# A change to a kernel

A Trainium2 kernel in raw Bass. Each change is traced through the code before it is run; then its result is given, and at the end why.

## The inputs

From the reference program:

~~~python
kernel_name = 'mk_conv_seq_d2_conv_nchw256_e588f0'
~~~

The reference program's inputs, by name, type and shape:

~~~text
x: float32 [8, 256, 128, 128]
L0_conv_pw1_w: float32 [256, 256]
L0_conv_pw1_b: float32 [256]
L0_conv_fc1_w: float32 [512, 256]
L0_conv_fc1_b: float32 [512]
L0_conv_fc2_w: float32 [256, 512]
L0_conv_fc2_b: float32 [256]
L0_conv_off_w: float32 [6, 256]
L0_conv_off_b: float32 [6]
L0_conv_dw3: float32 [256, 1, 3, 3]
L0_conv_dw5: float32 [256, 1, 5, 5]
L0_conv_dw7: float32 [256, 1, 7, 7]
L0_conv_pw_w: float32 [256, 768]
L0_conv_pw_b: float32 [256]
L1_conv_w_in: float32 [16, 256]
L1_conv_w_out: float32 [256, 16]
~~~

## The kernel

This version passes the check below. Parts that the changes do not touch are left out, as marked.

~~~python
from contextlib import ExitStack
import numpy as np
import concourse.bass as bass
from concourse import mybir
F32 = mybir.dt.float32
F16 = mybir.dt.float16
ALU = mybir.AluOpType
ACT = mybir.ActivationFunctionType
AX = mybir.AxisListType
P = 128
B, C = 8, 256
KH = C // P
PIX = P * P
ROWS = 4
CHUNK = ROWS * P
NCH = P // ROWS
XSLOTS = 4
PAD = 3
YP = P + 2 * PAD
TAP_ROWS = [(0, 3), (-1, 3), (1, 3), (-2, 2), (2, 2), (-3, 1), (3, 1)]
TSLOTS = sum(k for _, k in TAP_ROWS)
TCOLS = TSLOTS * P
PERIOD = 8
VCH = 4
BL = 32
HALF = NCH // 2
CR = 4
NV = P // VCH
HID = 2 * C
M = 16
NBINS = 180
OUT3 = 3 * P
OHU = 16
NOH = P // OHU
PW_SCALE = 64.0
PW1_SCALE = 8.0
# ... lines 37 to 42 stand in the diff
        def sb(name, shape, dt=F32):
            return ctx.enter_context(nc.sbuf_tensor(name, shape, dt))
        def sem(name):
            return ctx.enter_context(nc.semaphore(name))
        names = ["w1T", "b1col", "fc1b", "fc2bB", "offT", "offbB", "pwT", "pwb", "winT",
                 "dft_fwd", "dft_c", "dft_s", "dft_ns", "inv_cs", "inv_nsc", "inv_c", "inv_ns",
                 "ident", "lower", "theta", "gain_lo", "gain_d", "high16", "band", "istap", "binrow", "centers"]
        k = {}
        for name in names:
            src = t[name]
            k[name] = sb("k_" + name, list(src.shape), F16 if name == "band" else F32)
        bias_hl = sb("bias_hl", [BL + 1, CHUNK], F16)
        w1h = sb("w1h", [P, KH, C], F16)
        w1l = sb("w1l", [P, KH, C], F16)
        ones16 = sb("ones16", [P, P], F16)
        ones = sb("ones", [P, P])
        wo16 = sb("wo16", [3 * M, C], F16)
        wol = sb("wol", [3 * M, C], F16)
        zeros16 = sb("zeros16", [1, NBINS], F16)
        arena = sb("arena", [P, 2 * P * YP], F16)
        hT = [arena[:, i * P * YP:(i + 1) * P * YP].rearrange("p (c y) -> p c y", y=YP) for i in range(2)]
        work2 = sb("work2", [P, 2 * 2 * TCOLS + 4 * OUT3 * 2], F16)
        gst0 = 4 * TCOLS
        gst = [work2[:, gst0 + 2 * OUT3 * s:gst0 + 2 * OUT3 * (s + 1)].bitcast(F32) for s in range(4)]
        MP = M * P
        f1 = work2[:, 0:4 * MP].bitcast(F32).rearrange("p (m c) -> p m c", m=M)
        mag_a = work2[:, 0:2 * MP].bitcast(F32)
        mag_b = work2[:, 2 * MP:4 * MP].bitcast(F32)
        gn = work2[:, 0:8 * P].bitcast(F32).rearrange("p (i u) -> p i u", i=4)
        bins = work2[0:1, 4 * MP:4 * MP + 14 * (NBINS + 2)].bitcast(F32).rearrange("p (i b) -> p i b", i=7)
        b1row = work2[0:BL + 1, 0:2 * CHUNK].bitcast(F32)
        b1h = work2[0:BL + 1, 2 * CHUNK:3 * CHUNK]
        woT = work2[0:3 * M, 3 * CHUNK:3 * CHUNK + 2 * C].bitcast(F32)
        G = ROWS * OUT3
# ... lines 77 to 85 left out
        assert t3 >= 2 * G and CR == 4
        FC = 2 * KH * HID
        fc1T = work3[:, 4 * MP:4 * MP + FC].bitcast(F32).rearrange("p (h o) -> p h o", h=KH)
        fc2T = work3[:, 4 * MP + FC:4 * MP + 2 * FC].bitcast(F32).rearrange("p (h o) -> p h o", h=HID // P)
        work5 = sb("work5", [P, 2 * OHU * NBINS], F16)
        onehot = [work5[:, i * OHU * NBINS:(i + 1) * OHU * NBINS].rearrange("p (u b) -> p u b", u=OHU) for i in range(2)]
        at = [0]
        def temp(*shape):
            size = int(np.prod(shape))
            a = work5[:, at[0]:at[0] + 2 * size].bitcast(F32)
            at[0] += 2 * size
            return a.rearrange("p (a b) -> p a b", a=shape[0]) if len(shape) == 2 else a
        hidb, g2b, pwm = temp(HID // P, P), temp(KH, P), temp(3, C)
        z, zm, gt, eq, zd = temp(C), temp(C), temp(C), temp(C), temp(P)
        assert at[0] <= 2 * OHU * NBINS
# ... lines 101 to 106 left out
        vbase = [sb(f"vbase{i}", [P, VCH, TSLOTS, PERIOD]) for i in range(2)]
        vsum = sb("vsum", [P, VCH, TSLOTS, PERIOD])
        vhl = [[sb(f"v{'hl'[h]}{i}", [P, VCH, TSLOTS, PERIOD], F16) for h in range(2)] for i in range(2)]
# ... lines 110 to 112 left out
        xs = sb("xs", [P, KH, NCH])
        relu_hi = sb("relu_hi", [P, NCH])
        xsum = sb("xsum", [P, KH])
        gap = sb("gap", [P, KH])
        hid_raw = sb("hid_raw", [P, HID // P])
        hid = sb("hid", [P, HID // P])
# ... lines 119 to 124 left out
        off = sb("off", [P, 6])
        offt = sb("offt", [P, 6])
        th = sb("th", [P, 6])
        s1p = sb("s1p", [P, 3])
        rs = sb("rs", [P, 3])
        rq = sb("rq", [P, 3])
        R = sb("R", [P, TSLOTS])
        shifts = sb("shifts", [P, TSLOTS, PERIOD])
        sc = sb("sc", [P, 3])
# ... lines 134 to 143 left out
        ps = [ctx.enter_context(nc.psum_tensor(f"ps{i}", [P, 512], F32)) for i in range(8)]
        g_dram = nc.dram_tensor("conv_out", [P, P, OUT3], F32, kind="Internal").ap()
        y_dram = nc.dram_tensor("block_out", [KH, P, PIX], F32, kind="Internal").ap()
# ... lines 147 to 151 left out
        xh_done = sem("xh_done")
# ... lines 153 to 155 left out
        fc_pe, fc_act, fc_dve = sem("fc_pe"), sem("fc_act"), sem("fc_dve")
# ... lines 157 to 181 left out
        VS = 3 * NV
# ... lines 183 to 329 left out
        def _(pool):
# ... lines 331 to 336 left out
            def phase_a(n):
# ... lines 338 to 340 left out
                with pool.Fori(0, NCH) as c:
                    for h in range(2):
                        if h == 0:
                            pool.wait_ge(hi_done, n * NCH + (c + 1))
                        else:
                            pool.wait_ge(lo_done, n * NCH + (c + 1 + C2))
                        pool.sem_inc(passed["pool"], 1)
                        pool.wait_ge(sum_step, n * SS + c * 2 + (1 + h))
                        PL.tensor_tensor(relu_lo[:, :].rearrange("p (y c) -> p y c", y=ROWS),
                                         relu_lo[:, :].rearrange("p (y c) -> p y c", y=ROWS),
                                         hT[h][:, :, bass.ds(c * ROWS + PAD, ROWS)].rearrange("p c y -> p y c"), ALU.add)\
                            .then_inc(sum_step, 1)
            def load_taps(n, c, i):
                pool.wait_ge(v_step, n * VS + c * 6 + (3 * i + 1))
                pool.sem_inc(passed["pool"], 1)
                pool.dma_start(vbase[i][:], t["taps"][:, bass.ds((c * 2 + i) * VCH, VCH), :, :]).then_inc(v_in[i], 16)
            def split_taps(n, c, i, more=True):
                step = n * VS + c * 6 + 3 * i
                if more:
                    load_taps(n, c + i, 1 - i)
                pool.wait_ge(v_in[i], n * (16 * NV // 2) + c * 16 + 16)
                pool.wait_ge(v_step, step + CS)
                pool.sem_inc(passed["pool"], 1)
                PL.tensor_tensor(vsum[:], vbase[i][:], shifts[:].unsqueeze(1).to_broadcast([P, VCH, TSLOTS, PERIOD]),
                                 ALU.add).then_inc(v_step, 1)
                pool.wait_ge(t_ready, n * P + c * (2 * VCH) + (i * VCH + CV - VCH))
                pool.wait_ge(v_step, step + CS + 1)
                pool.sem_inc(passed["pool"], 1)
                PL.tensor_copy(vhl[i][0][:], vsum[:]).then_inc(v_step, 1)
                pool.wait_ge(v_step, step + CS + 2)
                PL.tensor_tensor(vhl[i][1][:], vsum[:], vhl[i][0][:], ALU.subtract).then_inc(v_step, 1)
            def add_block(n, j, s):
                pool.wait_ge(mix_out, (n - 1) * NCH + j * 4 + (s + 1 + C2))
                pool.wait_ge(x_in[s], n * XI + j * 16 + (XI1 + 16))
# ... lines 375 to 381 stand in the diff
                with pool.Fori(0, J4 - 1) as j:
                    for i in range(2):
                        split_taps(n, j * 2 + (i + 1), 0)
                        split_taps(n, j * 2 + (i + 1), 1)
                        if mix:
                            add_block(n, j, 2 * i)
                            add_block(n, j, 2 * i + 1)
                split_taps(n, NV // 2 - 1, 0)
                split_taps(n, NV // 2 - 1, 1, more=False)
                if mix:
                    for s in range(4):
                        add_block(n, J4 - 1, s)
            def phase_d(n):
                with pool.Fori(0, J4) as j:
                    for s in range(4):
                        pool.wait_ge(gh_done, n * NCH + j * 4 + (s + 1))
                        PL.tensor_tensor(glo[s % 2], gl[s % 2], gh[s % 2], ALU.subtract).then_inc(glo_done, 1)
            phase_a(0)
            phase_c(0, False)
            phase_d(0)
            with pool.Fori(1, B) as n:
                phase_a(n)
                phase_c(n, True)
                phase_d(n)
            with pool.Fori(0, J4) as j:
                for s in range(4):
                    add_block(B, j, s)
        @block.scalar
        def _(act):
            S = nc.scalar
            for s in range(4):
                act.sem_inc(g_out[s], 16)
            for s in range(2):
                act.sem_inc(y_out[s], 16)
            act.sem_inc(ha_out, C2)
            act.sem_inc(conv_out, CR)
            act.sem_inc(mix_out, C2)
            act.wait_ge(consts_in, 16 * (len(names) + 2))
            S.copy(wo16[:, :], woT).then_inc(setup, 1)
            act.wait_ge(setup, SETUP)
            def flat(ap):
                return ap.rearrange("p m c -> p (m c)")
            def high_input(n, j, s):
                act.wait_ge(x_in[s], n * XI + j * 16 + 16)
                for h in range(KH):
                    ins = S.activation(xh[s % 2][:, h, :], xr[s][:, h, :], ACT.Identity,
                                       accum_out=xs[:, h, bass.ds(j * 4 + s, 1)])
                ins.then_inc(xh_done, 1)
            def relu_chunk(n, j, s):
                g = s % 2
                act.wait_ge(ha_ready, n * NCH + j * 4 + (s + 1))
                act.wait_ge(ha_out, n * NCH + j * 4 + (s + 1))
                S.activation(relu_out[:, g, :], ps[g][:, :], ACT.Relu, bias=k["b1col"][:, 1:2], scale=1.0 / PW1_SCALE,
                             accum_out=relu_hi[:, bass.ds(j * 4 + s, 1)]).then_inc(ha_out, 1)
                act.wait_ge(hb_ready, n * NCH + j * 4 + (s + 1 + CX))
                S.activation(
                    hT[0][:, :, bass.ds((j * 4 + s) * ROWS + PAD, ROWS)].rearrange("p c y -> p y c"),
                    ps[2 + g][:, :].rearrange("p (y c) -> p y c", y=ROWS), ACT.Relu).then_inc(hi_done, 1)
            def phase_a(n):
                with act.Fori(0, J4 - 1) as j:
                    for s in range(4):
                        relu_chunk(n, j, s)
                        high_input(n, j + (s + 2) // 4, (s + 2) % 4)
                for s in range(4):
                    relu_chunk(n, J4 - 1, s)
# ... lines 447 to 453 stand in the diff
                S.activation(th[:, 3:6], offt[:, 3:6], ACT.Tanh).then_inc(fc_act, 1)
            def mix_group(n, j, g):
                act.wait_ge(mix_ready, (n - 1) * NCH + j * 4 + (g + 1))
                act.wait_ge(y_out[g % 2], (n - 1) * YI + j * 32 + (YI // 2 + 16 * (g // 2 + 1)))
                for h in range(KH):
                    ins = S.copy(yst[g % 2][:, h, :], ps[4 + 2 * (g % 2) + h][:, :])
                ins.then_inc(mix_out, 1)
            def phase_c(n, mix):
                with act.Fori(0, J4) as j:
                    for g in range(4):
                        for s in range(4):
                            act.wait_ge(conv_ready, n * P + j * 16 + (4 * g + s + 1 + CR))
                            act.wait_ge(g_out[s], n * (16 * P // 4) + j * 64 + 16 * (g + 1))
                            S.copy(gst[s], ps[s][:, 0:OUT3]).then_inc(conv_out, 1)
                        if mix:
                            mix_group(n, j, g)
            def phase_d(n):
                act.wait_ge(g_early, n * 16 + 16)
                act.sem_inc(passed["act"], 1)
                with act.Fori(0, J4) as j:
                    for s in range(4):
                        g = s % 2
                        act.wait_ge(g_in[g], n * (16 * NCH // 2) + j * 32 + 16 * (s // 2 + 1))
                        act.wait_ge(pw_ready, n * NCH + j * 4 + (s + 1))
                        S.copy(gh[g], gl[g]).then_inc(gh_done, 1)
                        act.wait_ge(x_in[s], n * XI + j * 16 + (2 * XI1 + 16))
                        for h in range(KH):
                            S.activation(xr[s][:, h, :], xr[s][:, h, :], ACT.Identity,
                                         bias=k["pwb"][:, h:h + 1]).then_inc(xb_done, 1)
            def phase_e1(n):
                for g in range(0, 8, 2):
                    act.wait_ge(l_pe, n * LP + (g + 1))
                    S.copy(flat(f1[:, 2 * g:2 * g + 2, :]), ps[g % 4][:, :]).then_inc(l_act, 1)
                for g in range(4):
                    act.wait_ge(l_pe, n * LP + (9 + 2 * g))
                    S.copy(flat(f2[:, 0, 4 * g:4 * g + 4, :]), ps[4 + g % 2][:, :]).then_inc(l_act, 1)
            def magnitudes(n):
                act.wait_ge(l_act, n * LA + 8)
                act.wait_ge(l_pe, n * LP + 16)
                S.activation(mag_a, flat(f2[:, 0, :, :]), ACT.Square).then_inc(l_act, 1)
                act.wait_ge(l_dve, n * LD + 10)
                S.activation(mag_b, mag_a, ACT.Sqrt).then_inc(l_act, 1)
            def columns_back(n, g):
                act.wait_ge(l_pe, n * LP + (19 + g))
                S.copy(flat(f1[:, 2 * g:2 * g + 2, :]), ps[g % 4][:, :]).then_inc(l_act, 1)
            def rows_back(n):
                for g in range(4):
                    act.wait_ge(l_pe, n * LP + (27 + g))
                    S.copy(flat(enh_hl[:, 0, 4 * g:4 * g + 4, :]), ps[4 + g % 3][:, :]).then_inc(l_act, 1)
            high_input(0, 0, 0)
            high_input(0, 0, 1)
            phase_a(0)
            phase_b(0)
            phase_c(0, False)
            phase_d(0)
            phase_e1(0)
            with act.Fori(1, B) as n:
                high_input(n, 0, 0)
# ... lines 512 to 520 stand in the diff
                phase_d(n)
                phase_e1(n)
            magnitudes(B - 1)
            for g in range(8):
                columns_back(B - 1, g)
            rows_back(B - 1)
            with act.Fori(0, J4) as j:
                for g in range(4):
                    mix_group(B, j, g)
        @block.vector
        def _(dve):
            V = nc.vector
            dve.sem_inc(x_used, CX)
            dve.sem_inc(lo_done, C2)
            dve.sem_inc(t_ready, CV)
            dve.sem_inc(xp_out, C2)
            V.memset(ones[:, :], 1.0).then_inc(setup, 1)
            V.memset(ones16[:, :], 1.0).then_inc(setup, 1)
            V.memset(zeros16[:, :], 0.0).then_inc(setup, 1)
            V.memset(hp[:, :], 0.0).then_inc(setup, 1)
            V.memset(bias_hl[:, :], 0.0).then_inc(setup, 1)
            dve.wait_ge(setup, SETUP - 7)
            V.tensor_scalar(b1h, b1row, PW1_SCALE, None, ALU.mult).then_inc(setup, 1)
            V.tensor_scalar(w1h[:, :, :], k["w1T"][:], PW1_SCALE, None, ALU.mult).then_inc(setup, 1)
            dve.wait_ge(setup, SETUP - 5)
            V.tensor_copy(bias_hl[0:1, :], b1h[0:1, :]).then_inc(setup, 1)
            V.scalar_tensor_tensor(out=bias_hl[BL:BL + 1, :], in0=b1row[BL:BL + 1, :], scalar=PW1_SCALE,
                                   in1=b1h[BL:BL + 1, :], op0=ALU.mult, op1=ALU.subtract).then_inc(setup, 1)
            V.scalar_tensor_tensor(out=w1l[:, :, :], in0=k["w1T"][:], scalar=PW1_SCALE, in1=w1h[:, :, :],
                                   op0=ALU.mult, op1=ALU.subtract).then_inc(setup, 1)
            V.tensor_copy(wol[0:2 * M, :], wo16[0:2 * M, :]).then_inc(setup, 1)
            V.tensor_tensor(wol[2 * M:3 * M, :], woT[2 * M:3 * M, :], wo16[2 * M:3 * M, :], ALU.subtract)\
                .then_inc(setup, 1)
            def flat(ap):
# ... lines 555 to 561 left out
            def low_input(n, j, s):
                dve.wait_ge(xh_done, n * NCH + j * 4 + (s + 1))
# ... lines 564 to 584 left out
                        if i % 2 == 0:
                            histogram_piece(n - 1, jj, i // 2)
                        chunk(n, jj, i)
                for c in range(NCH // 2, NCH):
                    chunk(n, c // 8, c % 8, more=c < NCH - 2)
                    if c == HALF:
                        histogram_out(n - 1)
                    if c == HALF + 2:
                        smooth(n - 1)
                    if c == HALF + 3:
                        find_peaks(n - 1)
                    if c == HALF + 4:
                        candidates(n - 1)
                    if c == HALF + 5:
                        take_largest(n - 1, 0)
                    if c == HALF + 6:
                        take_largest(n - 1, 1)
                    if c == HALF + 7:
                        single_peak(n - 1)
                    if c == HALF + 10:
                        near_peak(n - 1, 0)
                    if c == HALF + 11:
                        near_peak(n - 1, 1)
                    if c == HALF + 12:
                        gain_map(n - 1)
                    if c >= HALF + 12:
                        apply_gain(n - 1, c - HALF - 12)
            def phase_b(n):
                steps = [0]
                def step(ins):
                    steps[0] += 1
                    ins.then_inc(fc_dve, 1)
                def fc(ins):
                    step(ins)
# ... lines 619 to 655 stand in the diff
                fc(V.tensor_reduce(zc[:, :], zd, AX.X, ALU.add))
                fc(V.tensor_scalar(gt, zm, zc[:, 0:1], None, ALU.is_gt))
                fc(V.tensor_scalar(eq, zm, zc[:, 0:1], None, ALU.is_equal))
                fc(V.tensor_tensor(eq, eq, k["lower"][:], ALU.mult))
# ... lines 660 to 668 stand in the diff
            def phase_c(n):
                dve.sem_inc(passed["dve"], 1)
                with dve.Fori(0, NV // 2) as c:
                    for i in range(2):
                        dve.wait_ge(v_step, n * VS + c * 6 + (3 * i + CS + 3))
                        for ci in range(VCH):
                            u = ci % CR
                            dve.wait_ge(conv_ready, n * P + c * (2 * VCH) + (i * VCH + ci + 1))
                            for h in range(2):
                                ins = V.tensor_tensor(
                                    toep[u][h].rearrange("p (t a r) -> p t a r", t=TSLOTS, r=PERIOD),
                                    vhl[i][h][:, ci, :, :].unsqueeze(2).to_broadcast([P, TSLOTS, P // PERIOD, PERIOD]),
                                    k["band"][:].rearrange("p (a r) -> p a r", r=PERIOD).unsqueeze(1)
                                    .to_broadcast([P, TSLOTS, P // PERIOD, PERIOD]), ALU.mult)
                            ins.then_inc(t_ready, 1)
            def phase_d(n):
                def block_sum(j, s):
                    g = s % 2
                    dve.wait_ge(pw_ready, n * NCH + j * 4 + (s + 1 + C2))
                    dve.wait_ge(xb_done, n * (KH * NCH) + j * 8 + KH * (s + 1))
                    dve.wait_ge(y_out[g], n * YI + j * 32 + 16 * (s // 2 + 1))
                    dve.wait_ge(xp_ready, n * NCH + j * 4 + (s + 1))
                    for h in range(KH):
                        ins = V.scalar_tensor_tensor(out=yst[g][:, h, :], in0=ps[2 * g + h][:, :], scalar=1.0 / (PW1_SCALE * PW_SCALE),
                                                     in1=xr[s][:, h, :], op0=ALU.mult, op1=ALU.add)
                    ins.then_inc(x_used, 1)
                def project_out(j, s):
                    dve.wait_ge(xp_ready, n * NCH + j * 4 + (s + 1 + C2))
                    V.tensor_copy(xproj[:, :, bass.ds((j * 4 + s) * ROWS, ROWS)].rearrange("p m y -> p y m"),
                                  ps[4 + s % 2][:, 0:ROWS * M].rearrange("p (y m) -> p y m", y=ROWS)).then_inc(xp_out, 1)
                block_sum(0, 0)
                with dve.Fori(0, J4 - 1) as j:
                    for s in range(4):
                        block_sum(j + (s + 1) // 4, (s + 1) % 4)
# ... lines 703 to 722 left out
            def magnitudes(n):
# ... lines 724 to 726 left out
                link(n, V.tensor_tensor(mag_b, flat(f2[:, 1, :, :]), flat(f2[:, 1, :, :]), ALU.mult))
                dve.wait_ge(l_act, n * LA + 9)
                link(n, V.tensor_tensor(mag_a, mag_a, mag_b, ALU.add))
                dve.wait_ge(l_act, n * LA + 10)
                link(n, V.tensor_reduce(mag[:, :], mag_b.rearrange("p (m u) -> p u m", m=M), AX.X, ALU.add))
                link(n, V.tensor_tensor(magm[:, :], mag[:, :], k["high16"][:], ALU.mult))
# ... lines 733 to 743 left out
            def smooth(n):
                dve.wait_ge(l_pe, n * LP + 17)
                link(n, V.tensor_copy(hp[:, 1:NBINS + 1], ps[5][0:1, 0:NBINS]))
                link(n, V.tensor_scalar(a_, hp[:, 0:N], 0.25, None, ALU.mult))
                link(n, V.scalar_tensor_tensor(out=b_, in0=hp[:, 1:N + 1], scalar=0.5, in1=a_, op0=ALU.mult, op1=ALU.add))
                link(n, V.scalar_tensor_tensor(out=es, in0=hp[:, 2:N + 2], scalar=0.25, in1=b_, op0=ALU.mult, op1=ALU.add))
                link(n, V.tensor_copy(e[:, 0:1], e[:, N:N + 1]))
                link(n, V.tensor_copy(e[:, N + 1:N + 2], e[:, 1:2]))
            def find_peaks(n):
                link(n, V.tensor_reduce(pc[:, 0:1], es, AX.X, ALU.add))
                link(n, V.tensor_scalar(pc[:, 1:2], pc[:, 0:1], 1.0 / N, None, ALU.mult))
# ... lines 755 to 757 left out
                link(n, V.tensor_tensor(p1, p1, a_, ALU.mult))
                link(n, V.tensor_tensor(p1, p1, b_, ALU.mult))
            def candidates(n):
                link(n, V.tensor_reduce(pc[:, 2:3], p1, AX.X, ALU.add))
                link(n, V.tensor_scalar(pc[:, 3:4], pc[:, 2:3], 0.5, None, ALU.is_lt))
                link(n, V.tensor_scalar(p1, p1, pc[:, 3:4], None, ALU.max))
                link(n, V.tensor_scalar(a_, p1, 1.0, BIG, ALU.subtract, ALU.mult))
                link(n, V.tensor_tensor(b_, p1, es, ALU.mult))
                link(n, V.tensor_tensor(msk, b_, a_, ALU.add))
            def take_largest(n, i):
                link(n, V.tensor_reduce(pc[:, 4 + i:5 + i], msk, AX.X, ALU.max))
                link(n, V.tensor_scalar(a_, msk, pc[:, 4 + i:5 + i], None, ALU.is_equal))
                link(n, V.scalar_tensor_tensor(out=key, in0=a_, scalar=-1000.0, in1=k["binrow"][:], op0=ALU.mult, op1=ALU.add))
                link(n, V.tensor_reduce(pc[:, 6 + i:7 + i], key, AX.X, ALU.min))
                link(n, V.tensor_scalar(oh1, key, pc[:, 6 + i:7 + i], None, ALU.is_equal))
                link(n, V.tensor_tensor(b_, oh1, k["centers"][:], ALU.mult))
                link(n, V.tensor_reduce(pc[:, 8 + i:9 + i], b_, AX.X, ALU.add))
                if i == 0:
                    link(n, V.scalar_tensor_tensor(out=msk, in0=oh1, scalar=-2.0 * BIG, in1=msk, op0=ALU.mult, op1=ALU.add))
            def single_peak(n):
                link(n, V.tensor_scalar(pc[:, 10:11], pc[:, 2:3], 1.5, None, ALU.is_gt))
                link(n, V.tensor_scalar(pc[:, 11:12], pc[:, 10:11], -1.0, 1.0, ALU.mult, ALU.add))
                link(n, V.tensor_tensor(pc[:, 12:13], pc[:, 8:9], pc[:, 11:12], ALU.mult))
                link(n, V.scalar_tensor_tensor(out=pc[:, 9:10], in0=pc[:, 9:10], scalar=pc[:, 10:11], in1=pc[:, 12:13],
                                               op0=ALU.mult, op1=ALU.add))
                assert done[0] == 51, done
            def near_peak(n, i):
# ... lines 785 to 788 left out
                link(n, V.scalar_tensor_tensor(out=gn[:, 3, :], in0=gn[:, 2, :], scalar=-1.0, in1=gn[:, 2, :],
                                               op0=ALU.mult, op1=ALU.max))
                link(n, V.tensor_scalar(gn[:, 2, :], gn[:, 3, :], -1.0, float(np.float32(np.pi)), ALU.mult, ALU.add))
                link(n, V.tensor_tensor(gn[:, 3, :], gn[:, 3, :], gn[:, 2, :], ALU.min))
                link(n, V.tensor_scalar(gn[:, i, :], gn[:, 3, :], float(np.float32(np.radians(15.0))), None, ALU.is_le))
            def gain_map(n):
                link(n, V.tensor_tensor(gn[:, 2, :], gn[:, 0, :], gn[:, 1, :], ALU.max))
                link(n, V.tensor_tensor(gn[:, 3, :], gn[:, 2, :], k["gain_d"][:], ALU.mult))
                link(n, V.tensor_tensor(gain[:, :], gn[:, 3, :], k["gain_lo"][:], ALU.add))
            def apply_gain(n, q):
                maps = f2[:, :, q * (M // 4):(q + 1) * (M // 4), :]
                st(n, V.tensor_tensor(maps, maps, gain[:, :].unsqueeze(1).unsqueeze(1).to_broadcast([P, 2, M // 4, P]),
                                      ALU.mult))
            def rows_back(n):
                assert done[0] == 69, done
# ... lines 804 to 807 left out
                assert done[0] == LD, done
# ... lines 809 to 846 left out
        def _(pe):
# ... lines 848 to 865 left out
            def chunk(n, jj, i):
                g = i % 2
                pe.wait_ge(xh_done, n * NCH + jj * 8 + (i + 1))
# ... lines 869 to 874 left out
                pe.sem_inc(passed["pe"], 1)
                for h in range(KH):
                    mm = T.matmul(ps[g][:, :], w1h[:, h, P:C], xl[g][:, h, :], start=False, stop=(h == KH - 1),
                                  skip_group_check=True)
                mm.then_inc(ha_ready, 1)
                pe.wait_ge(lo_done, n * NCH + jj * 8 + (i + 1))
                T.matmul(ps[2 + g][:, :], ones16[0:BL + 1, :], bias_hl[:, :], start=True, stop=False, skip_group_check=True)
                for r in range(ROWS):
                    for h in range(KH):
                        for part, w in ((xh, w1h), (xh, w1l), (xl, w1h)):
                            mm = T.matmul(ps[2 + g][:, r * P:(r + 1) * P], part[g][:, h, r * P:(r + 1) * P], w[:, h, 0:P],
                                          start=False, stop=(r == ROWS - 1 and h == KH - 1 and part is xl),
                                          skip_group_check=True)
                mm.then_inc(hb_ready, 1)
            def phase_a(n, enhance):
                if enhance:
                    for c in range(NCH):
                        chunk(n, c // 8, c % 8)
                        if c == 1:
                            pe.wait_ge(ms_done, (n - 1) * (2 * NOH) + 2)
                            start_histogram()
                        if c < HALF and c % 2:
                            histogram_piece(n - 1, c // 8, c % 8 // 2)
                        if c == HALF + 1:
                            histogram_sum(n - 1)
                        if c == HALF + 9:
                            spread_peaks(n - 1)
                else:
                    with pe.Fori(0, J4 // 2) as jj:
                        for i in range(8):
                            chunk(n, jj, i)
                pe.wait_ge(ha_out, n * NCH + (NCH + C2))
                pe.wait_ge(lo_done, n * NCH + (NCH + C2))
# ... lines 908 to 924 stand in the diff
                                      start=(h == 0), stop=(h == KH - 1))
# ... lines 926 to 939 stand in the diff
            def mix_group(n, j, g):
                i = g // 2
                pe.wait_ge(e_in[i], (n - 1) * (32 * J4) + j * 32 + 32)
                pe.wait_ge(mix_out, (n - 1) * NCH + j * 4 + (g + 1))
                for h in range(KH):
                    mm = T.matmul(ps[4 + 2 * (g % 2) + h][:, :], wol[:, h * P:(h + 1) * P],
                                  enh_in[i][:, (g % 2) * CHUNK:(g % 2 + 1) * CHUNK], start=True, stop=True)
                mm.then_inc(mix_ready, 1)
            def phase_c(n, mix):
                with pe.Fori(0, J4) as j:
                    for c in range(16):
                        u = c % CR
                        pe.wait_ge(t_ready, n * P + j * 16 + (c + 1 + CV))
                        pe.wait_ge(conv_out, n * P + j * 16 + (c + 1))
                        col = 0
                        for i, (dy, q) in enumerate(TAP_ROWS):
                            for hd, hw in ((0, 0), (0, 1), (1, 0)):
                                mm = T.matmul(ps[u][:, 0:q * P],
                                              hT[hd][:, bass.ds(j * 16 + c, 1), PAD + dy:PAD + dy + P].rearrange("p c y -> p (c y)"),
                                              toep[u][hw][:, col:col + q * P],
                                              start=(i == 0 and hd + hw == 0), stop=(i == len(TAP_ROWS) - 1 and hd == 1),
                                              skip_group_check=True)
                            col += q * P
                        mm.then_inc(conv_ready, 1)
                        if mix and c % 4 == 3:
                            mix_group(n, j, c // 4)
            def phase_d(n):
                def pointwise(j, s):
                    g = s % 2
                    pe.wait_ge(gh_done, n * NCH + j * 4 + (s + 1))
                    pe.wait_ge(x_used, n * XQ + j * 4 + (s + CX + 2 * NCH - 1))
                    parts = [a.rearrange("p (y q x) -> p q y x", y=ROWS, q=3) for a in (gh[g], glo[g])]
                    for i, (w, d) in enumerate(((pwh, 0), (pwl, 0), (pwh, 1))):
# ... lines 973 to 989 left out
                pe.wait_ge(fc_dve, n * FD + FD)
# ... lines 991 to 1012 left out
                    if g >= 2:
                        pe.wait_ge(l_act, n * LA + (5 + g - 2))
                    T.matmul(ps[4 + g % 2][:, :], k["dft_c"][:], re, start=True, stop=False)
                    T.matmul(ps[4 + g % 2][:, :], k["dft_s"][:], im, start=False, stop=True).then_inc(l_pe, 1)
                    if g >= 2:
                        pe.wait_ge(l_dve, n * LD + (5 + g - 2))
                    T.matmul(ps[6 + g % 2][:, :], k["dft_c"][:], im, start=True, stop=False)
                    T.matmul(ps[6 + g % 2][:, :], k["dft_ns"][:], re, start=False, stop=True).then_inc(l_pe, 1)
            def histogram_sum(n):
                pe.wait_ge(l_dve, n * LD + 13)
                pe.sem_inc(passed["pe"], 1)
                T.matmul(ps[5][0:1, 0:NBINS], ones[0:2, 0:1], h2[:, :], start=True, stop=True).then_inc(l_pe, 1)
            def spread_peaks(n):
                pe.wait_ge(l_dve, n * LD + 51)
                pe.sem_inc(passed["pe"], 1)
                T.matmul(ps[6][:, 0:2], ones[0:1, :], pc[:, 8:10], start=True, stop=True).then_inc(l_pe, 1)
            def columns_back(n, g):
                pe.wait_ge(l_dve, n * LD + (66 + g // 2))
                pe.sem_inc(passed["pe"], 1)
                if g >= 4:
                    pe.wait_ge(l_act, n * LA + (11 + g - 4))
                for i in range(2):
                    m = 2 * g + i
                    T.matmul(ps[g % 4][:, i * 2 * P:(i + 1) * 2 * P], f2[:, 0, m, :], k["inv_cs"][:], start=True, stop=False)
                    mm = T.matmul(ps[g % 4][:, i * 2 * P:(i + 1) * 2 * P], f2[:, 1, m, :], k["inv_nsc"][:], start=False, stop=True)
                mm.then_inc(l_pe, 1)
            def rows_back(n):
                pe.wait_ge(l_act, n * LA + 18)
                for g in range(4):
                    if g == 3:
                        pe.wait_ge(l_dve, n * LD + 70)
                    for i in range(4):
                        m = 4 * g + i
                        T.matmul(ps[4 + g % 3][:, i * P:(i + 1) * P], f1[:, m, 0:P], k["inv_c"][:], start=True, stop=False)
# ... lines 1047 to 1074 stand in the diff
                phase_e1(n)
            pe.wait_ge(ms_done, (B - 1) * (2 * NOH) + 2)
            start_histogram()
            with pe.Fori(0, NOH // 4) as jj:
                for i in range(4):
                    histogram_piece(B - 1, jj, i)
            histogram_sum(B - 1)
            spread_peaks(B - 1)
            for g in range(8):
                columns_back(B - 1, g)
            rows_back(B - 1)
            with pe.Fori(0, J4) as j:
                for g in range(4):
                    mix_group(B, j, g)
def geometry():
    f = np.float32
    pi = f(np.pi)
    dy, dx = np.meshgrid(np.arange(-P // 2, P // 2, dtype=f), np.arange(-P // 2, P // 2, dtype=f), indexing="ij")
    angle = np.arctan2(dy.astype(np.float64), dx)
    theta = (angle.astype(f) + pi).astype(f)
    high = np.sqrt(dy * dy + dx * dx) > f(0.3 * (P // 2))
    step = (np.arange(NBINS, dtype=f) / f(NBINS)).astype(f)
    edges = np.concatenate([pi * step, [pi]]).astype(f)
    folded = np.mod((angle + np.pi).astype(f), pi)
    bins = np.clip(np.searchsorted(edges, folded.reshape(-1), side="left") - 1, 0, NBINS - 1).reshape(P, P)
    order = (np.arange(P) + P // 2) % P
    theta, high, bins = (a[np.ix_(order, order)] for a in (theta, high, bins))
    onehot = (bins[:, :, None] == np.arange(NBINS)).astype(np.float16)
    lo = np.where(high, f(0.8), f(1.0)).astype(f)
    hi = np.where(high, f(1.2), f(1.0)).astype(f)
    return {"theta": theta, "gain_lo": lo, "gain_d": (hi - lo).astype(f), "high16": high.astype(f) / f(M),
            "onehot": onehot, "binrow": np.arange(NBINS, dtype=f)[None],
            "centers": ((edges[:-1] + edges[1:]) * f(0.5)).astype(f)[None]}
def tables():
# ... lines 1109 to 1116 left out
    out["istap"] = tap_rows([np.ones((P, 1, size, size), np.float32) for size in (7, 5, 3)])[:, 0]
# ... lines 1118 to 1121 left out
def tap_rows(dws):
    padded = []
    for dw in dws:
        size = dw.shape[-1]
        full = np.zeros((P, 2 * PAD + 1, PERIOD), np.float32)
# ... lines 1127 to 1130 left out
    index = (np.arange(P)[:, None] - np.arange(PERIOD)[None, :] + PAD) % PERIOD
    return np.ascontiguousarray(np.moveaxis(rows[:, :, index], 2, 0))
def kernel(**inputs):
# ... lines 1134 to 1139 left out
    arrays = {
        "x": a["x"].reshape(B, KH, P, PIX),
        "w1T": halves(a[L0 + "pw1_w"].T), "b1col": halves(a[L0 + "pw1_b"]),
        "b1row": np.tile(a[L0 + "pw1_b"][:P], (BL + 1, ROWS)),
        "fc1T": halves(a[L0 + "fc1_w"].T), "fc1b": halves(a[L0 + "fc1_b"]),
        "fc2T": halves(a[L0 + "fc2_w"].T), "fc2bB": np.tile(a[L0 + "fc2_b"][None], (P, 1)),
        "offT": halves(a[L0 + "off_w"][order].T), "offbB": np.tile(a[L0 + "off_b"][order][None], (P, 1)),
        "pwT": np.transpose(pw, (2, 1, 0)), "pwb": halves(a[L0 + "pw_b"]),
# ... lines 1148 to 1155 left out
    t["out"] = nc.dram_tensor("out", (B, KH, P, PIX), F32, kind="ExternalOutput").ap()
# ... lines 1157 to 1159 left out
~~~

## The check

Each version is built for the chip and then run in the instruction-level simulator with its race detector on. The run must end, and the outputs must be finite and agree with the reference within bounds. A version can fail by a data race, a semaphore race, a deadlock, NaN or inf, wrong values, a read of memory that it has not written, or a refusal by the build. The simulator fills memory that was never written with NaN and refuses most reads of bytes that still belong to an earlier tile.

## Change 1, to the kernel above

~~~diff
--- before.py
+++ after.py
@@ -37,6 +37,7 @@
 SATURATED = 16.63553
 XQ = 3 * NCH
 FD, FA = 37, 3
+OFFSETS, SHIFTS = 24, 31
 LP, LA, LD = 30, 22, 73
 def build(nc, t):
     with ExitStack() as ctx:
@@ -375,7 +376,7 @@
                 PL.tensor_tensor(yst[s % 2][:], yst[s % 2][:], xr[s][:], ALU.add).then_inc(x_used, 1)
             def phase_c(n, mix):
                 load_taps(n, 0, 0)
-                pool.wait_ge(fc_dve, n * FD + 13)
+                pool.wait_ge(fc_dve, n * FD + SHIFTS)
                 pool.sem_inc(passed["pool"], 1)
                 split_taps(n, 0, 0)
                 split_taps(n, 0, 1)
@@ -447,7 +448,7 @@
                     if s < 2:
                         high_input(n, J4 - 1, s + 2)
             def phase_b(n):
-                act.wait_ge(fc_dve, n * FD + 6)
+                act.wait_ge(fc_dve, n * FD + OFFSETS)
                 S.activation(offt[:, :], off[:, :], ACT.Tanh).then_inc(fc_act, 1)
                 act.wait_ge(fc_act, n * FA + 1)
                 S.activation(th[:, 0:3], offt[:, 0:3], ACT.Tanh, scale=0.5).then_inc(fc_act, 1)
@@ -512,9 +513,10 @@
                 high_input(n, 0, 1)
                 magnitudes(n - 1)
                 phase_a(n)
-                columns_back(n - 1, 0)
+                for g in range(5):
+                    columns_back(n - 1, g)
                 phase_b(n)
-                for g in range(1, 8):
+                for g in range(5, 8):
                     columns_back(n - 1, g)
                 rows_back(n - 1)
                 phase_c(n, True)
@@ -619,37 +621,26 @@
                     dve.wait_ge(fc_dve, n * FD + steps[0])
                 def fc_products(i):
                     dve.wait_ge(fc_pe, n * 5 + (i + 1))
+                dve.wait_ge(xh_done, n * NCH + NCH)
+                fc(V.tensor_reduce(xsum[:, :], xs[:, :, :], AX.X, ALU.add))
+                fc_products(1)
+                fc(V.scalar_tensor_tensor(out=gap[:, :], in0=ps[7][:, 0:KH], scalar=1.0 / PIX, in1=k["b1col"][:],
+                                          op0=ALU.mult, op1=ALU.add))
+                fc_products(2)
+                fc(V.tensor_tensor(hid_raw[:, :], ps[7][:, KH:KH + HID // P], k["fc1b"][:], ALU.add))
+                fc(V.tensor_scalar(hid[:, :], hid_raw[:, :], 0.0, None, ALU.max))
+                for i in range(HID // P):
+                    fc(V.tensor_scalar(hidb[:, i, :], ones[:, :], hid[:, i:i + 1], None, ALU.mult))
+                assert steps[0] == 8, steps
                 dve.wait_ge(ha_out, n * NCH + (NCH + C2))
                 fc(V.tensor_reduce(g2[:, 1:2], relu_hi[:, :], AX.X, ALU.add))
-                fc_products(1)
+                fc_products(3)
                 step(V.tensor_scalar(g2s[:, 0:1], ps[7][:, 6:7], 1.0 / (PW1_SCALE * PIX), None, ALU.mult))
                 fc(V.tensor_scalar(g2s[:, 1:2], g2[:, 1:2], 1.0 / PIX, None, ALU.mult))
                 for i in range(KH):
                     fc(V.tensor_scalar(g2b[:, i, :], ones[:, :], g2s[:, i:i + 1], None, ALU.mult))
-                fc_products(2)
-                fc(V.tensor_tensor(off[:, :], ps[7][:, 8:14], k["offbB"][:], ALU.add))
-                dve.wait_ge(fc_act, n * FA + FA)
-                fc(V.tensor_scalar(s1p[:, :], th[:, 0:3], 0.5, 1.5, ALU.mult, ALU.add))
-                fc(V.reciprocal(rs[:, :], s1p[:, :]))
-                fc(V.tensor_tensor(rq[:, :], th[:, 3:6], rs[:, :], ALU.mult))
-                at = 0
-                for q, rows_q in (3, 3), (2, 2), (1, 2):
-                    fc(V.tensor_copy(R[:, at:at + rows_q * q].rearrange("p (a q) -> p a q", q=q),
-                                     rq[:, 0:q].unsqueeze(1).to_broadcast([P, rows_q, q])))
-                    at += rows_q * q
-                fc(V.tensor_tensor(shifts[:], R[:, :].unsqueeze(2).to_broadcast([P, TSLOTS, PERIOD]), k["istap"][:], ALU.mult))
                 assert steps[0] == 13, steps
-                dve.wait_ge(xh_done, n * NCH + NCH)
-                fc(V.tensor_reduce(xsum[:, :], xs[:, :, :], AX.X, ALU.add))
-                fc_products(3)
-                fc(V.scalar_tensor_tensor(out=gap[:, :], in0=ps[7][:, 0:KH], scalar=1.0 / PIX, in1=k["b1col"][:],
-                                          op0=ALU.mult, op1=ALU.add))
                 fc_products(4)
-                fc(V.tensor_tensor(hid_raw[:, :], ps[7][:, KH:KH + HID // P], k["fc1b"][:], ALU.add))
-                fc(V.tensor_scalar(hid[:, :], hid_raw[:, :], 0.0, None, ALU.max))
-                for i in range(HID // P):
-                    fc(V.tensor_scalar(hidb[:, i, :], ones[:, :], hid[:, i:i + 1], None, ALU.mult))
-                fc_products(5)
                 fc(V.tensor_tensor(z, ps[7][:, 2 * P:2 * P + C], k["fc2bB"][:], ALU.add))
                 fc(V.tensor_scalar(zm, z, SATURATED, None, ALU.min))
                 fc(V.tensor_tensor(zd, zm[:, 0:P], k["ident"][:], ALU.mult))
@@ -660,9 +651,25 @@
                 fc(V.tensor_tensor(gt, gt, eq, ALU.add))
                 fc(V.tensor_reduce(rank[:, :], gt, AX.X, ALU.add))
                 fc(V.tensor_scalar(mask[:, :], rank[:, :], float(P) - 0.5, None, ALU.is_lt))
+                fc_products(5)
+                fc(V.tensor_tensor(off[:, :], ps[7][:, 8:14], k["offbB"][:], ALU.add))
+                assert steps[0] == OFFSETS, steps
+                dve.wait_ge(fc_act, n * FA + FA)
+                fc(V.tensor_scalar(s1p[:, :], th[:, 0:3], 0.5, 1.5, ALU.mult, ALU.add))
+                fc(V.reciprocal(rs[:, :], s1p[:, :]))
+                fc(V.tensor_tensor(rq[:, :], th[:, 3:6], rs[:, :], ALU.mult))
+                at = 0
+                for q, rows_q in (3, 3), (2, 2), (1, 2):
+                    step(V.tensor_copy(R[:, at:at + rows_q * q].rearrange("p (a q) -> p a q", q=q),
+                                       rq[:, 0:q].unsqueeze(1).to_broadcast([P, rows_q, q])))
+                    at += rows_q * q
+                dve.wait_ge(fc_dve, n * FD + steps[0])
+                fc(V.tensor_tensor(shifts[:], R[:, :].unsqueeze(2).to_broadcast([P, TSLOTS, PERIOD]), k["istap"][:], ALU.mult))
+                assert steps[0] == SHIFTS, steps
                 fc(V.tensor_scalar(sc[:, :], s1p[:, :], mask[:, 0:1], PW_SCALE, ALU.mult, ALU.mult))
                 for q in range(3):
-                    fc(V.tensor_scalar(pwm[:, q, :], k["pwT"][:, q, :], sc[:, q:q + 1], None, ALU.mult))
+                    step(V.tensor_scalar(pwm[:, q, :], k["pwT"][:, q, :], sc[:, q:q + 1], None, ALU.mult))
+                dve.wait_ge(fc_dve, n * FD + steps[0])
                 fc(V.tensor_copy(pwh[:, :, :], pwm))
                 fc(V.tensor_tensor(pwl[:, :, :], pwm, pwh[:, :, :], ALU.subtract))
                 assert steps[0] == FD, steps
@@ -908,17 +915,18 @@
                 pe.sem_inc(passed["pe"], 1)
             def relu_sums(n):
                 pe.wait_ge(sum_step, n * SS + SS)
+                pe.wait_ge(fc_dve, n * FD + 3)
                 pe.sem_inc(passed["pe"], 1)
                 for y in range(ROWS):
                     mm = T.matmul(ps[7][:, 6:7], relu_lo[:, y * P:(y + 1) * P], ones[:, 0:1], start=(y == 0), stop=(y == ROWS - 1))
                 mm.then_inc(fc_pe, 1)
             def offset_products(n):
-                pe.wait_ge(fc_dve, n * FD + 5)
+                pe.wait_ge(fc_dve, n * FD + 14)
                 for h in range(KH):
                     mm = T.matmul(ps[7][:, 8:14], g2b[:, h, :], k["offT"][:, h, :], start=(h == 0), stop=(h == KH - 1))
                 mm.then_inc(fc_pe, 1)
             def mean_products(n):
-                pe.wait_ge(fc_dve, n * FD + 14)
+                pe.wait_ge(fc_dve, n * FD + 1)
                 for o in range(KH):
                     for h in range(KH):
                         mm = T.matmul(ps[7][:, o:o + 1], k["w1T"][:, h, o * P:(o + 1) * P], xsum[:, h:h + 1],
@@ -926,14 +934,14 @@
                 mm.then_inc(fc_pe, 1)
             def fc1_products(n):
                 pe.wait_ge(fcw_in, n * 32 + 32)
-                pe.wait_ge(fc_dve, n * FD + 15)
+                pe.wait_ge(fc_dve, n * FD + 2)
                 for o in range(HID // P):
                     for h in range(KH):
                         mm = T.matmul(ps[7][:, KH + o:KH + o + 1], fc1T[:, h, o * P:(o + 1) * P], gap[:, h:h + 1],
                                       start=(h == 0), stop=(h == KH - 1))
                 mm.then_inc(fc_pe, 1)
             def fc2_products(n):
-                pe.wait_ge(fc_dve, n * FD + 21)
+                pe.wait_ge(fc_dve, n * FD + 10)
                 for i in range(HID // P):
                     mm = T.matmul(ps[7][:, 2 * P:2 * P + C], hidb[:, i, :], fc2T[:, i, :], start=(i == 0), stop=(i == HID // P - 1))
                 mm.then_inc(fc_pe, 1)
@@ -1047,28 +1055,28 @@
                         mm = T.matmul(ps[4 + g % 3][:, i * P:(i + 1) * P], f1[:, m, P:2 * P], k["inv_ns"][:], start=False, stop=True)
                     mm.then_inc(l_pe, 1)
             phase_a(0, False)
-            relu_sums(0)
-            offset_products(0)
             mean_products(0)
             fc1_products(0)
+            relu_sums(0)
             fc2_products(0)
+            offset_products(0)
             phase_c(0, False)
             phase_d(0)
             phase_e1(0)
             with pe.Fori(1, B) as n:
                 phase_a(n, True)
                 columns_back(n - 1, 0)
+                mean_products(n)
+                columns_back(n - 1, 1)
+                fc1_products(n)
+                columns_back(n - 1, 2)
                 relu_sums(n)
+                columns_back(n - 1, 3)
+                fc2_products(n)
+                columns_back(n - 1, 4)
                 offset_products(n)
-                for g in range(1, 4):
+                for g in range(5, 8):
                     columns_back(n - 1, g)
-                mean_products(n)
-                columns_back(n - 1, 4)
-                fc1_products(n)
-                columns_back(n - 1, 5)
-                columns_back(n - 1, 6)
-                fc2_products(n)
-                columns_back(n - 1, 7)
                 rows_back(n - 1)
                 phase_c(n, True)
                 phase_d(n)
~~~

### Trace

**Step 1. The diff, hunk by hunk.**
- Constants `OFFSETS, SHIFTS = 24, 31`, both counts of `fc_dve`.
- Pool `phase_c` waits `n * FD + SHIFTS` instead of 13 before reading `shifts`.
- ACT `phase_b` waits for 24 instead of 6 before reading `off`.
- ACT runs `columns_back` 0..4 before `phase_b` and 5..7 after it (banks 0..3, `f1`, `l_act`).
- DVE `phase_b` takes the order mean/fc1, relu sums, fc2/mask, offsets, shifts. Three `R` copies and three `pwm` writes become `step` followed by one wait.
- PE wait numbers become relu_sums +3 (new), offset 14, mean 1, fc1 2, fc2 10. All five write `ps[7]`.
- PE call order becomes mean, fc1, relu, fc2, offset, with `columns_back` 0..4 interleaved.

**Step 2. Do the DVE counts match?** `xsum` 1, `gap` 2, `hid_raw` 3, `hid` 4. `HID // P` = 512/128 = 4, so `hidb` is 5..8, as the assert says. `g2` 9, `g2s` 10 and 11, `g2b` 12 and 13, matching the next assert. `z` 14, `zm` 15, `zd` 16, `zc` 17, `gt` 18, `eq` 19 and 20, `gt` 21, `rank` 22, `mask` 23, `off` 24 = OFFSETS. `s1p` 25, `rs` 26, `rq` 27, `R` 28..30, `shifts` 31 = SHIFTS. `sc` 32, `pwm` 33..35, `pwh` 36, `pwl` 37 = FD. All asserts hold.

**Step 3. The `fc_pe` numbers.** `fc_products(i)` waits `n * 5 + (i + 1)`, so `fc_products(1)` at n=0 needs 2. Only one product has run by then. In the passing order the same wait at 2 stood after `relu_sums` alone, while `offset_products` needed `fc_dve` 5, which lies behind that wait. One increment of `fc_pe` outside the five products must therefore exist; its line is left out. With that base of 1, the new order mean, fc1, relu, fc2, offset gives 2, 3, 4, 5, 6, the values of `fc_products(1..5)` in the new DVE order.

**Step 4. Can bank 7 collide?** The Trainium skill's PSUM page says that a TensorE write and a VectorE read of one bank and quadrant at once raise an error, even at disjoint columns. Each product must therefore wait for the previous read.
- mean writes columns 0:2 after step 1; `gap` (step 2) reads them.
- fc1 waits 2, after `gap` has finished.
- `relu_sums` waits `n * FD + 3`, after `hid_raw` read 2:6.
- fc2 waits 10, after `g2s[:, 0:1]` read column 6; this also covers `hidb` (8).
- offset waits 14, after `z` read 256:512; this also covers `g2b` (13).

Every `start=True` clears bits in the bank, but each earlier group is finished by then. mean runs its `o` groups one after another.

Could mean of image n meet an older reader of bank 7? It waits for DVE step 1 of n, behind all earlier DVE work. ACT's `mix_group` read precedes, in ACT order, the high inputs that `xh_done` reports. Closed.

**Step 5. Is wait 10 ambiguous, since steps 10 and 11 are issued with no wait between them?** Both come from the VectorE queue, which the skill's PSUM page calls strict FIFO, so the tenth increment belongs to step 10. Step 11 reads `g2` and writes another column. `dve.wait_ge(fc_dve, ...)` after step 11 covers both columns before `g2b` reads them.

**Step 6. The unwaited groups.** `R` copies write columns 0:9, 9:13, 13:15 and read `rq`, whose `fc` waited at 27. `dve.wait_ge(fc_dve, n * FD + steps[0])` then waits for 30 before `shifts` reads `R`. `pwm` writes planes 0, 1, 2 from the settled `sc`, and the wait for 35 precedes `pwh`. The Vector page's warning that DRAIN does not protect a same-engine read after write is met by these waits.

**Step 7. Is there a cycle for n >= 1?** PE: cb0 needs `l_dve` 66, which `apply_gain` gives inside DVE `phase_a`, ahead of `phase_b`. Then mean(1), cb1, fc1(2), cb2, relu(3 and `sum_step`), cb3, fc2(10). cb4 needs `l_act` 11, given by ACT cb0. ACT runs cb0..cb4 before `phase_b`; its cb4 waits `l_pe` 23, which PE gives before offset. DVE reaches step 23 with no wait on ACT beyond `xh_done` and `ha_out`, both from `phase_a`. PE offset needs 14. DVE 24 then releases ACT, whose `fc_act` releases step 25. PE cb5..cb7 need `l_act` 12..14, given by ACT cb1..cb3, already done. ACT cb5..cb7 follow PE. `rows_back` needs `l_act` 18, given by cb7. No cycle on these lines.

At n=0 there are no column calls and the chain is shorter. What releases the `fcw_in` load is left out, so an earlier fc1 cannot be tested against it.

**Step 8. Column copies earlier on ACT and PE.** cb1 now writes bank 1 before `relu_sums`. PE's `phase_a` ends with `ha_out` and `lo_done` at their last values, so banks 0..3 have been read. `f1` overlays `mag_a` and `gn`, whose last DVE use is `gain_map`; the count 66 lies behind that. No `phase_b` temporary lies in `work2`.

**Step 9. Removed or moved waits.** `ha_out` formerly stood first in DVE `phase_b`; now `xh_done` does. `xsum` needs only `xs`. ACT runs `high_input`, which writes `xs`, 2 + 28 + 2 = 32 times per image, which `n * NCH + NCH` covers. `relu_hi` is still read after `ha_out`.

The first write to `work5`, which overlays `onehot`, is now `hidb` at step 5 instead of `g2b`. It comes after `fc_products(2)`, and the TensorE page has matmuls completing in program order, so all histogram matmuls reading `onehot` are done. The next `onehot` load is on unseen lines.

`xs`, `relu_hi`, `off` and `th` are rewritten by the next image only after ACT passed 24 or DVE passed its own order; `relu_lo` after Pool passed 31, behind the relu sums.

**Step 10. Operands.** No new operand shape or memory appears; the same instructions moved. Results keep their arithmetic.

**Step 11. Weighing.** No fault follows from the printed lines. The riskiest new access is fc2's write into `ps[7]` beside the read of column 6, closed by `pe.wait_ge(fc_dve, n * FD + 10)`. Residual doubt lies in the hidden queue that loads the fc weights and `onehot`. The version is expected to pass.

Verdict before the run: it passes the check (chance of passing: 87 in 100).

### Result

The version passed the check.

## Why change 1 passed

A near version failed with a data race:

~~~text
PsumBankConflict: PSUM bank conflict (core 0): PE WRITE(ps7) and the earlier DVE READ(ps7) both use PSUM bank 7, partitions 0-31, and nothing orders them: the earlier instruction is DVE instruction #79 and engine PE is only synchronized with DVE instructions through #78.
Prior Instruction I-3804 : DVE TensorTensor wait:S[fc_pe]>=3 out=[dt.float32@hid_raw_set:[[4, 128], [1, 4]]] in=[dt.float32@ps7_set+2:[[512, 128], [1, 4]], dt.float32@k_fc1b_set:[[4, 128], [1, 4]]] op=AluOpType.add  update:S[fc_dve]++1
[cut]
~~~

From that version to this one:

~~~diff
--- before.py
+++ after.py
@@ -916,4 +916,5 @@
             def relu_sums(n):
                 pe.wait_ge(sum_step, n * SS + SS)
+                pe.wait_ge(fc_dve, n * FD + 3)
                 pe.sem_inc(passed["pe"], 1)
                 for y in range(ROWS):
@@ -921,5 +922,5 @@
                 mm.then_inc(fc_pe, 1)
             def offset_products(n):
-                pe.wait_ge(fc_dve, n * FD + 13)
+                pe.wait_ge(fc_dve, n * FD + 14)
                 for h in range(KH):
                     mm = T.matmul(ps[7][:, 8:14], g2b[:, h, :], k["offT"][:, h, :], start=(h == 0), stop=(h == KH - 1))
@@ -941,5 +942,5 @@
                 mm.then_inc(fc_pe, 1)
             def fc2_products(n):
-                pe.wait_ge(fc_dve, n * FD + 8)
+                pe.wait_ge(fc_dve, n * FD + 10)
                 for i in range(HID // P):
                     mm = T.matmul(ps[7][:, 2 * P:2 * P + C], hidb[:, i, :], fc2T[:, i, :], start=(i == 0), stop=(i == HID // P - 1))
~~~

All five products of the new order write bank 7: `ps[7][:, 0:KH]`, `ps[7][:, KH:KH + HID // P]`, `ps[7][:, 6:7]`, `ps[7][:, 2 * P:2 * P + C]` and `ps[7][:, 8:14]`. Between them the DVE reads that bank. The skill's PSUM page says two engines on one bank and quadrant collide even at disjoint columns, so a product needs a wait for the last DVE read as well as for its own operands.

The easiest break was `relu_sums`. Its operand wait is `pe.wait_ge(sum_step, n * SS + SS)`, which says nothing of DVE's `phase_b` reads of bank 7. After fc1, PE is ordered with DVE only through `gap`, count 2. The read of fc1's columns, `fc(V.tensor_tensor(hid_raw[:, :], ps[7][:, KH:KH + HID // P], ...))`, is count 3, and `pe.wait_ge(fc_dve, n * FD + 3)` covers it.

The near version lacks that line. Its message names the `hid_raw` read, waiting `S[fc_pe]>=3`, as DVE #79, with PE synchronized only through #78. The writer is given only as `PE WRITE(ps7)`; likely it is the first matmul of `relu_sums`.

The other two raised waits do the same work: 8 covers `hidb` but not the column 6 read at 10, and 13 covers `g2b` but not the `z` read at 14. The near run stopped earlier, so neither is shown failing: not run.

On a chip. No chip run of this version is shown, and a pass in the simulator leaves that open.

The trace in hindsight. The forecast was right. Step 4 decided it: it lists each product with the preceding DVE read and names `n * FD + 3`, 10 and 14. Recounted: `gap` 2, `hid_raw` 3, `g2s[:, 0:1]` 10, `z` 14, `off` 24, `shifts` 31, `pwl` 37. Step 11 named fc2's wait as riskiest; the near run shows the `relu_sums` wait was the one met first, though step 4 had closed both. 

Step 3 inferred an extra `fc_pe` increment from left-out lines. The message's `S[fc_pe]>=3` on the `hid_raw` read agrees with it: two products plus a base of 1. The pass settles, in the simulator, the doubt over the `fcw_in` and `onehot` loads.

To carry over. When products that share one PSUM bank are reordered, check for each that its wait covers the last read of the bank by the other engine, since a wait for its own operands can be met before that read.
